# A change to a kernel

A Trainium2 kernel in raw Bass. Each change is traced through the code before it is run; then its result is given, and at the end why.

## The inputs

From the reference program:

~~~python
kernel_name = 'mk_rec_standalone_d1_rec_r8_ae1014'
_drawn_inputs = setup_inputs
def setup_inputs(seed: int=0):
    np.random.seed(seed)
    _w = jnp.asarray
    def _rec_inputs():
        import jax
        import jax.numpy as jnp
        _rk = jax.random.key(seed)
        r_x0 = -0.000520686 + 1.00062 * jax.random.normal(jax.random.fold_in(_rk, 1), (2048, 32, 32), jnp.float32)
        return r_x0
    r_x0 = _rec_inputs()
    def _L0_rec_setup():
        import jax, jax.numpy as jnp
        import numpy as np
        B, M, D = (256, 32, 32)
        H1, H2 = (128, 64)
        def _cin_layer(x0, x, kernel):
            m = x0.shape[1]
            h_prev = x.shape[1]
            W = kernel.reshape(m, h_prev, kernel.shape[1])
            return jnp.einsum('bmd,bhd,mho->bod', x0, x, W)
        key = jax.random.key(seed)
        ks = jax.random.split(key, 5)
        x0 = jax.random.normal(ks[0], (B, M, D), dtype=jnp.float32)
        k1 = jax.random.normal(ks[1], (M * M, M), dtype=jnp.float32) * 0.05
        k2 = jax.random.normal(ks[2], (M * M, H1), dtype=jnp.float32) * 0.05
        k3 = jax.random.normal(ks[3], (M * H1, H2), dtype=jnp.float32) * 0.05
        kf = jax.random.normal(ks[4], (M + H1 + H2, 1), dtype=jnp.float32) * 0.05
        return {'x0': x0, 'k1': k1, 'k2': k2, 'k3': k3, 'kf': kf}
    _L0_rec_all = _L0_rec_setup()
    _L0_rec_in = {k: v for k, v in _L0_rec_all.items() if k in ('k1', 'k2', 'k3', 'kf')}
    del _L0_rec_all
    return {'r_x0': r_x0, 'L0_rec_k1': _L0_rec_in['k1'], 'L0_rec_k2': _L0_rec_in['k2'], 'L0_rec_k3': _L0_rec_in['k3'], 'L0_rec_kf': _L0_rec_in['kf']}
def setup_inputs(seed=0):
    import zlib
    import numpy as np
    out = dict(_drawn_inputs(seed))
    spreads = {}
    factors = {}
    for name, (base, spread) in spreads.items():
        noise = np.random.default_rng([zlib.crc32(name.encode()), seed]).standard_normal(out[name].shape)
        drawn = base * np.exp(spread * noise) if base else spread * noise
        out[name] = jnp.asarray(drawn.astype(out[name].dtype))
    for name, factor in factors.items():
        out[name] = (out[name] * factor).astype(out[name].dtype)
    return out
~~~

## The kernel

This version passes the check below. Lines that stand in the diff are not repeated here, as marked.

~~~python
from contextlib import ExitStack
import numpy as np
import concourse.bass as bass
from concourse import mybir
F32 = mybir.dt.float32
BF16 = mybir.dt.bfloat16
ALU = mybir.AluOpType
ACT = mybir.ActivationFunctionType
AX = mybir.AxisListType
B, M, D = 2048, 32, 32
H1, H2 = 128, 64
G = M
Q = 4
P = Q * M
BLOCK = 4096
BLOCKS = B * D // BLOCK
CHUNK = 512
HALF = BLOCK // 2
PAIRS = HALF // CHUNK
PAIR = 2 * CHUNK
QUARTER = BLOCK // Q
# ... lines 22 to 48 stand in the diff
        def pb(name, shape):
            return ctx.enter_context(nc.psum_tensor(name, shape, F32))
        def sem(name):
            return ctx.enter_context(nc.semaphore(name))
        r0 = [sb(f"r0_{u}", [P, BLOCK]) for u in range(2)]
# ... lines 54 to 89 stand in the diff
        xs_in = [sem(f"xs_in{u}") for u in range(2)]
# ... lines 91 to 130 stand in the diff
            def load_x4(s, u):
# ... lines 132 to 153 stand in the diff
                    nxt = (u + 1) % 2
                    inner = not isinstance(k, int)
                    if inner or k + 1 < blocks:
                        sp.wait_ge(split_ready, k + 2)
                        sp.wait_ge(xs_free, k + 2)
                        place_parts(nxt)
                    if inner or k + 3 < blocks:
                        load_x4(k + 3, nxt)
                    if inner or k + 1 < blocks:
                        if not inner and k == 0:
                            sp.wait_ge(t_ready, 2)
                        wait(sp, products_ready, 3 * PAIRS * k)
                        load_r(k + 1, nxt)
                        wait(sp, acc_ready, PAIRS * k)
                        load_feat(k + 1, nxt)
            step(0)
            with sp.Fori(1, BLOCKS // 2 - 2) as it:
# ... lines 171 to 214 stand in the diff
                wait(act, xy_ready, g - 1)
                for half in range(2):
                    y = slice((2 * half + 1) * M, (2 * half + 2) * M)
                    x1 = slice(2 * half * M, (2 * half + 1) * M)
                    nc.scalar.activation(ysh[p][x1, :], acc[p][y, :], ACT.Identity, bias=kf1[y, :]
                                         ).then_inc(y_ready, 1)
            def step(it):
                for u in range(2):
                    k = 2 * it + u
                    for j in range(PAIRS):
                        g = PAIRS * k + j
                        p = j % 2
                        if j == 0:
# ... lines 228 to 243 stand in the diff
            step(0)
            with act.Fori(1, BLOCKS // 2 - 1) as it:
                step(it)
            step(BLOCKS // 2 - 1)
            for g in range(PAIRS * BLOCKS - 2, PAIRS * BLOCKS):
# ... lines 249 to 261 stand in the diff
                pool.wait_ge(mid_ready, n)
                nc.gpsimd.tensor_tensor(split[u][:, 2, :], low[u][:], split[u][:, 1, :], ALU.subtract
# ... lines 264 to 269 stand in the diff
                width = D // 2
                for n in range(LEVELS):
                    nc.gpsimd.tensor_tensor(tree[:, :, 0:width], src[:, :, 0:width], src[:, :, width:2 * width],
                                            ALU.add).then_inc(level, 1)
                    pool.wait_ge(level, LEVELS * k + n + 1)
                    src, width = tree, width // 2
                nc.gpsimd.tensor_tensor(sums[:, bass.ds(k * (PAIRS * BCH), PAIRS * BCH)], tree[:, :, 0], tree[:, :, 1],
                                        ALU.add).then_inc(sums_ready, 1)
                pool.wait_ge(sums_ready, k + 1)
            def step(it):
                for u in range(2):
                    k = 2 * it + u
                    if not isinstance(k, int) or k + 2 < BLOCKS:
                        split_low(u, k + 3)
                    if not isinstance(k, int) or k >= 1:
                        sum_over_d(k - 1, (u + 1) % 2)
            step(0)
# ... lines 287 to 297 stand in the diff
            dve.wait_ge(kf3_in, 16)
            dve.wait_ge(k3_in, 16)
            nc.vector.tensor_tensor(k3kf, k3s, kf3b[:].rearrange("h (one o) -> h one o", one=1)
# ... lines 301 to 349 stand in the diff
                        if not isinstance(g, int) or g >= 2:
# ... lines 351 to 404 stand in the diff
            for n in range(2):
# ... lines 406 to 418 stand in the diff
                    for j in range(PAIRS):
                        g = PAIRS * k + j
# ... lines 421 to 458 stand in the diff
~~~

## The check

Each version is built for the chip and then run in the instruction-level simulator with its race detector on. The run must end, and the outputs must be finite and agree with the reference within bounds. A version can fail by a data race, a semaphore race, a deadlock, NaN or inf, wrong values, a read of memory that it has not written, or a refusal by the build. The simulator fills memory that was never written with NaN and refuses most reads of bytes that still belong to an earlier tile. The race detector takes semaphore waits and drains, with what follows from them, as order. Queue order serves between TensorE's matmuls and transposes, except in the row-tile case below; on another engine it does not order a compute instruction's write after an earlier compute instruction's read, whatever the distance. It also counts as data races, when nothing orders them, two engines on one PSUM bank and 32-partition quadrant, reads included; two matmuls from different row tiles of one tiling mode into one bank and quadrant; and two Pool instructions in which different Q7 cores both read or both write the same 16 partitions, the cores being counted from each operand's start partition. A wait on an engine's compute instruction covers its earlier compute instructions. Most reads of SBUF or PSUM bytes last written under another tensor's name are refused, padding included.

## Change 1, to the kernel above

~~~diff
--- before.py
+++ after.py
@@ -22,27 +22,41 @@
 BCH = CHUNK // D
 PARTS = 3
 WRAP = 2 * M
-SHIFTS = [(0, 0), (1, 2), (18, 4), (4, 4)]
-ROWS = M + SHIFTS[1][0] + SHIFTS[1][1] * (Q - 1)
-TILES = [(0, 1), (0, 2), (1, 2), (0, 3)]
-SUM = 3
-def shift(n, q):
-    return SHIFTS[n][0] + SHIFTS[n][1] * q
+ZERO, A, B_, C = (0, 0), (9, 2), (6, 6), (7, 8)
+ROWS = M + A[0] + A[1] * (Q - 1)
+UV, UW, VW, WW = range(4)
+TILES = 4
+FIRST = {UV: (ZERO, A), UW: (ZERO, B_), VW: (A, C), WW: (B_, C)}
+SECOND = {UW: (ZERO, C), VW: (A, B_)}
+HALFWAY = slice((Q - 1) * M, P)
+def index(pair, q, i):
+    return tuple((i + first + step * q) % M for first, step in pair)
+def rows_of_tables():
+    orders = [[index(FIRST[t], q, i) for q in range(Q) for i in range(M)] for t in range(TILES)]
+    rows = [[a * M + c for a, c in o] for o in orders] + [[c * M + a for a, c in o] for o in orders]
+    return np.array(rows + [[(p % M) * (M + 1) for p in range(P)]])
 def selections():
-    r2 = np.zeros((PARTS, M, Q, M), np.float32)
-    both = np.zeros((PARTS, M, Q, M), np.float32)
+    pick = np.zeros((M, PARTS, Q, M), np.float32)
+    fold = np.zeros((Q, M, 2, M), np.float32)
+    home, fix = {}, np.zeros((P, 2, 2, P), np.float32)
     for q in range(Q):
         for i in range(M):
-            r2[:, (i + shift(2, q)) % M, q, i] += 1
-            both[:, i, q, i] += 1
-            both[:, (i + shift(3, q)) % M, q, i] += 1
-    fold = both[0].reshape(M, P).T
-    pick = np.stack([r2, both]).reshape(2, PARTS * M, P).transpose(1, 0, 2)
-    return np.ascontiguousarray(pick), np.ascontiguousarray(np.concatenate([fold, fold], 1))
+            for m in index((B_, C), q, i):
+                pick[m, :, q, i] += 1
+                fold[q, i, :, m] += 1
+            for n, t in enumerate((UV, WW)):
+                home[frozenset(index(FIRST[t], q, i))] = (n, q * M + i)
+    for source, t in enumerate((UW, VW)):
+        for q in range(Q):
+            for i in range(M):
+                n, row = home[frozenset(index(SECOND[t], q, i))]
+                fix[q * M + i, n, source, row] += 1
+    return (pick.reshape(PARTS * M, P),
+            np.concatenate([fix.reshape(P, 4 * P), fold.reshape(P, 2 * M)], axis=1))
 def wait(engine, semaphore, value):
     if not isinstance(value, int) or value > 0:
         engine.wait_ge(semaphore, value)
-def cin_kernel(nc, x_blk, k1, k2t, k3t, kf, pick, fold, out, t_tab, t0_tab):
+def cin_kernel(nc, x_blk, k1g, k2t, k3t, kf, pick, fixes, out, t_tab):
     with ExitStack() as ctx:
         def sb(name, shape, dt=F32):
             return ctx.enter_context(nc.sbuf_tensor(name, shape, dt))
@@ -54,36 +68,38 @@
         r1 = [sb(f"r1_{u}", [P, BLOCK]) for u in range(2)]
         x4 = [sb(f"x4_{u}", [P, QUARTER]) for u in range(2)]
         split = [sb(f"split_{u}", [P, PARTS, QUARTER], BF16) for u in range(2)]
-        xs = [sb(f"xs_{u}", [PARTS * M, BLOCK], BF16) for u in range(2)]
+        xs = [sb(f"xs_{u}", [M * PARTS, BLOCK], BF16) for u in range(2)]
         low = [sb(f"low_{u}", [P, QUARTER]) for u in range(2)]
         feat = [sb(f"feat_{u}", [P, HALF]) for u in range(2)]
         xy = [sb(f"xy_{u}", [3 * M, PAIRS * CHUNK]) for u in range(2)]
-        prod = [sb(f"prod_{p}", [P, len(TILES), PAIR]) for p in range(2)]
+        prod = [sb(f"prod_{p}", [P, TILES, PAIR]) for p in range(2)]
         ysh = [sb(f"ysh_{p}", [3 * M, CHUNK]) for p in range(2)]
         k3s = r0[1][:, 0:M * H2].rearrange("h (m o) -> h m o", o=H2)
         k3kf = r1[1][:, 0:M * H2].rearrange("h (m o) -> h m o", o=H2)
         k2s = r1[1][:, M * H2:M * H2 + M * G]
         kf3b = sb("kf3b", [H1, H2])
         vk = sb("vk", [H1, M + 1])
-        ts = sb("ts", [M + 1, M * G])
-        wl = sb("wl", [P, len(TILES), 2 * G])
-        wr = sb("wr", [P, len(TILES), 2 * G])
-        w = sb("w", [P, len(TILES), 2 * G])
-        wd = sb("wd", [2 * M, 2 * G])
+        ts = sb("ts", [M + 1, 2, M * G])
+        k1s = sb("k1s", [P, 2 * TILES + 1, G])
+        tl = sb("tl", [P, TILES, G])
+        tr = sb("tr", [P, TILES, G])
+        td = sb("td", [2 * M, G])
+        w = sb("w", [P, TILES, 2 * G])
         wf = sb("wf", [P, 4 * G])
         kf1 = sb("kf1", [P, 1])
-        pick32 = sb("pick32", [PARTS * M, 2, P])
-        picks = sb("picks", [PARTS * M, 2, P], BF16)
-        folds = sb("folds", [P, 2 * M])
+        pick32 = sb("pick32", [M * PARTS, P])
+        picks = sb("picks", [M * PARTS, P], BF16)
+        fixs = sb("fixs", [P, 4 * P + 2 * M])
         ones = sb("ones", [3 * M, 1])
         tree = sb("tree", [3 * M, PAIRS * BCH, D // 2])
         sums = sb("sums", [3 * M, BLOCKS * PAIRS * BCH])
         result = sb("result", [1, BLOCKS, 2, PAIRS * BCH])
         rot = [pb(f"rot_{p}", [P, PAIR]) for p in range(2)]
-        total = pb("total", [P, PAIR])
         acc = [pb(f"acc_{p}", [P, CHUNK]) for p in range(2)]
+        logit = [pb(f"logit_{h}", [2 * M, CHUNK]) for h in range(2)]
         k3_in, kf3_in, k2_in, kf2_in, kf1_in = (sem(n) for n in ("k3_in", "kf3_in", "k2_in", "kf2_in", "kf1_in"))
-        consts_in, k1_in = sem("consts_in"), sem("k1_in")
+        pick_in, fix_in, k1_in = sem("pick_in"), sem("fix_in"), sem("k1_in")
+        first_in = sem("first_in")
         t_out, t_in = sem("t_out"), sem("t_in")
         r_in = [sem(f"r_in{u}") for u in range(2)]
         x4_in = [sem(f"x4_in{u}") for u in range(2)]
@@ -91,40 +107,46 @@
         feat_in = [sem(f"feat_in{u}") for u in range(2)]
         stored = sem("stored")
         cleared, picks_ready, k3kf_ready, v_ready = sem("cleared"), sem("picks_ready"), sem("k3kf_ready"), sem("v_ready")
-        t_ready, ts_ready, w_ready, fold_ready, wf_ready = (
-            sem(n) for n in ("t_ready", "ts_ready", "w_ready", "fold_ready", "wf_ready"))
-        w_summed = sem("w_summed")
+        t_ready, ts_ready, w_ready, fix_ready, fixed, fold_ready, wf_ready = (
+            sem(n) for n in ("t_ready", "ts_ready", "w_ready", "fix_ready", "fixed", "fold_ready", "wf_ready"))
         high_ready, low_ready, mid_ready, split_ready = (
             sem(n) for n in ("high_ready", "low_ready", "mid_ready", "split_ready"))
         rot_ready = sem("rot_ready")
-        total_ready = sem("total_ready")
-        products_ready = sem("products_ready")
         xs_free = sem("xs_free")
         squares_ready = sem("squares_ready")
+        products_ready = sem("products_ready")
         feat_ready = sem("feat_ready")
         acc_ready = sem("acc_ready")
         y_ready = sem("y_ready")
         xy_ready = sem("xy_ready")
         level = sem("level")
         sums_ready = sem("sums_ready")
-        logits_ready, result_ready = sem("logits_ready"), sem("result_ready")
+        last_sums, logits_ready, result_ready = sem("last_sums"), sem("logits_ready"), sem("result_ready")
         LEVELS = 4
         block = ctx.enter_context(nc.Block())
         def x_rows(s, offset, pattern):
             return bass.AP(tensor=x_blk.tensor, offset=s * (ROWS * BLOCK) + offset, ap=pattern)
-        def table(tab, left, right, quadrants):
+        def table(left, right, quadrants=Q):
             (a, da), (c, dc) = left, right
-            return bass.AP(tensor=tab.tensor, offset=(a * WRAP + c) * G,
+            return bass.AP(tensor=t_tab.tensor, offset=(a * WRAP + c) * G,
                            ap=[[(da * WRAP + dc) * G, quadrants], [(WRAP + 1) * G, M], [1, G]])
-        def on_blocks(step):
-            return step(0), step, step
+        def part(r, j):
+            return r[:].rearrange("q (half j c) -> q half j c", half=2, c=CHUNK)[:, :, j, :]
+        LOGIT_PARTS = [(0, BLOCKS // 2), (BLOCKS // 2, BLOCKS - 1), (BLOCKS - 1, BLOCKS)]
+        def logit_place(s):
+            return M * (s // (BLOCKS // 2)), s % (BLOCKS // 2) * PAIRS * BCH
+        T_READS = 16 * (2 * TILES + 3)
         @block.sync
         def _(sp):
             def load_r(s, u):
                 sp.dma_start(r0[u][:], x_rows(s, 0, [[0, Q], [BLOCK, M], [1, BLOCK]])).then_inc(r_in[u], 16)
-                first, step = SHIFTS[1]
-                sp.dma_start(r1[u][:], x_rows(s, first * BLOCK, [[step * BLOCK, Q], [BLOCK, M], [1, BLOCK]])
+                sp.dma_start(r1[u][:], x_rows(s, A[0] * BLOCK, [[A[1] * BLOCK, Q], [BLOCK, M], [1, BLOCK]])
                              ).then_inc(r_in[u], 16)
+            def load_first(j):
+                for r, (first, step) in ((r0, ZERO), (r1, A)):
+                    sp.dma_start(part(r[0], j),
+                                 x_rows(0, first * BLOCK + j * CHUNK,
+                                        [[step * BLOCK, Q], [BLOCK, M], [HALF, 2], [1, CHUNK]])).then_inc(first_in, 16)
             def load_feat(s, u):
                 sp.dma_start(feat[u][2 * M:, :], x_rows(s, 0, [[HALF, 2], [BLOCK, M], [1, HALF]])
                              ).then_inc(feat_in[u], 16)
@@ -132,22 +154,24 @@
                 sp.dma_start(x4[u][:], x_rows(s, 0, [[QUARTER, Q], [BLOCK, M], [1, QUARTER]])
                              ).then_inc(x4_in[u], 16)
             def place_parts(u):
-                for part in range(PARTS):
-                    for c in range(Q):
-                        sp.dma_start(xs[u][part * M:(part + 1) * M, c * QUARTER:(c + 1) * QUARTER],
-                                     split[u][c * M:(c + 1) * M, part, :]).then_inc(xs_in[u], 16)
+                for c in range(Q):
+                    sp.dma_start(xs[u][:, c * QUARTER:(c + 1) * QUARTER], split[u][c * M:(c + 1) * M, :, :]
+                                 ).then_inc(xs_in[u], 16)
             sp.dma_start(kf3b[:], bass.AP(tensor=kf.tensor, offset=M + H1, ap=[[0, H1], [1, H2]])).then_inc(kf3_in, 16)
             sp.dma_start(k3s, k3t).then_inc(k3_in, 16)
-            sp.dma_start(vk[:, M:M + 1], kf[M:M + H1, :]).then_inc(kf2_in, 16)
+            load_x4(0, 0)
             sp.dma_start(k2s, k2t).then_inc(k2_in, 16)
-            load_x4(0, 0)
             load_x4(1, 1)
-            load_r(0, 0)
+            load_first(0)
             load_feat(0, 0)
             sp.wait_ge(split_ready, 1)
             sp.wait_ge(xs_free, 1)
             place_parts(0)
+            load_first(1)
             load_x4(2, 0)
+            sp.wait_ge(t_in, T_READS)
+            load_first(2)
+            load_first(3)
             def step(it, blocks=BLOCKS):
                 for u in range(2):
                     k = 2 * it + u
@@ -171,44 +195,46 @@
                 step(it)
             step(BLOCKS // 2 - 2)
             step(BLOCKS // 2 - 1)
+            flat_out, flat = out.rearrange("b one -> one b"), result[:].rearrange("one s h n -> one (s h n)")
+            most = (BLOCKS - 1) * 2 * PAIRS * BCH
             sp.wait_ge(result_ready, 4)
-            sp.dma_start(out.rearrange("b one -> one b"),
-                         result[:].rearrange("one s h n -> one (s h n)")).then_inc(stored, 16)
-            sp.wait_ge(stored, 16)
+            sp.dma_start(flat_out[:, 0:most], flat[:, 0:most]).then_inc(stored, 16)
+            sp.wait_ge(result_ready, 6)
+            sp.dma_start(flat_out[:, most:], flat[:, most:]).then_inc(stored, 16)
+            sp.wait_ge(stored, 32)
         @block.scalar
         def _(act):
-            act.dma_start(pick32[:], pick).then_inc(consts_in, 16)
-            act.dma_start(folds[:], fold).then_inc(consts_in, 16)
+            act.dma_start(vk[:, M:M + 1], kf[M:M + H1, :]).then_inc(kf2_in, 16)
+            act.dma_start(pick32[:], pick).then_inc(pick_in, 16)
+            act.dma_start(fixs[:], fixes).then_inc(fix_in, 16)
+            act.dma_start(k1s[:], k1g).then_inc(k1_in, 16)
             for half in range(2):
                 act.dma_start(kf1[(2 * half + 1) * M:(2 * half + 2) * M, :], kf[0:M, :]).then_inc(kf1_in, 16)
-            def high(u, n):
-                act.wait_ge(x4_in[u], 16 * (n // 2 + 1) if isinstance(n, int) else n)
+            def high(u):
                 nc.scalar.activation(split[u][:, 0, :], x4[u][:], ACT.Copy).then_inc(high_ready, 1)
             def mid(u):
                 nc.scalar.activation(split[u][:, 1, :], low[u][:], ACT.Copy).then_inc(mid_ready, 1)
-            for n in range(2):
-                act.wait_ge(x4_in[n], 16)
-                nc.scalar.activation(split[n][:, 0, :], x4[n][:], ACT.Copy).then_inc(high_ready, 1)
-                act.wait_ge(low_ready, n + 1)
-                mid(n)
-            act.wait_ge(ts_ready, 2)
-            for i in range(2):
-                for j in range(2):
-                    act.dma_start(t_tab[i * M:(i + 1) * M, j * M:(j + 1) * M, :],
-                                  ts[0:M, :].rearrange("p (m g) -> p m g", g=G)).then_inc(t_out, 16)
-            act.dma_start(t0_tab.rearrange("(one m) g -> one (m g)", one=1), ts[M:M + 1, :]).then_inc(t_out, 16)
-            act.wait_ge(k1_in, 16 * 10)
-            act.wait_ge(t_out, 16 * 5)
-            for t, (left, right) in enumerate(TILES):
-                short = t == SUM
-                act.dma_start(wl[:, t, G:], table(t_tab, SHIFTS[left], SHIFTS[right], Q)).then_inc(t_in, 16)
-                n = Q - 1 if short else Q
-                act.dma_start(wr[0:n * M, t, G:], table(t_tab, SHIFTS[right], SHIFTS[left], n)).then_inc(t_in, 16)
-            act.wait_ge(cleared, 2)
-            for half in range(2):
-                act.dma_start(wd[half * M:(half + 1) * M, G:], table(t_tab, (0, 0), (0, 0), 1)).then_inc(t_in, 16)
-                act.dma_start(wf[(2 + half) * M:(3 + half) * M, (2 * half + 1) * G:(2 * half + 2) * G],
-                              t0_tab).then_inc(t_in, 16)
+            act.wait_ge(x4_in[0], 16)
+            high(0)
+            act.wait_ge(x4_in[1], 16)
+            high(1)
+            act.wait_ge(low_ready, 1)
+            mid(0)
+            act.wait_ge(t_ready, 2)
+            for copy in range(2):
+                nc.scalar.copy(ts[:, copy, CHUNK:], rot[0][0:M + 1, CHUNK:]).then_inc(ts_ready, 1)
+            act.wait_ge(ts_ready, 4)
+            whole = t_tab.rearrange("p m g -> p (m g)")
+            both = ts[:].rearrange("p copy n -> p (copy n)")
+            act.dma_start(whole[0:M, :], both[0:M, :]).then_inc(t_out, 16)
+            act.dma_start(whole[M:2 * M + 1, :], both).then_inc(t_out, 16)
+            act.wait_ge(low_ready, 2)
+            mid(1)
+            act.wait_ge(t_out, 32)
+            for t in (UW, VW, UV, WW):
+                left, right = FIRST[t]
+                act.dma_start(tl[:, t, :], table(left, right)).then_inc(t_in, 16)
+                act.dma_start(tr[:, t, :], table(right, left)).then_inc(t_in, 16)
             act.wait_ge(kf1_in, 32)
             def shift_y(g, p):
                 act.wait_ge(acc_ready, g + 1)
@@ -228,16 +254,16 @@
                             act.wait_ge(feat_in[u], 16 * it + 16)
                             nc.scalar.activation(feat[u][0:2 * M, :], feat[u][2 * M:, :], ACT.Square
                                                  ).then_inc(feat_ready, 1)
-                        act.wait_ge(total_ready, g + 1)
+                        act.wait_ge(rot_ready, g + 1)
                         wait(act, acc_ready, g - 1)
-                        nc.scalar.activation(prod[p][:, SUM, :], total[:], ACT.Square).then_inc(squares_ready, 1)
+                        nc.scalar.activation(prod[p][:, WW, :], rot[p][:], ACT.Square).then_inc(squares_ready, 1)
                         if not isinstance(g, int) or g >= 2:
                             shift_y(g - 2, p)
                         if not isinstance(k, int) or k + 2 < BLOCKS:
                             if j == 0:
                                 act.wait_ge(x4_in[u], 16 * it + 32)
-                                act.wait_ge(xs_in[u], 16 * PARTS * Q * (it + 1))
-                                nc.scalar.activation(split[u][:, 0, :], x4[u][:], ACT.Copy).then_inc(high_ready, 1)
+                                act.wait_ge(xs_in[u], 16 * Q * (it + 1))
+                                high(u)
                             if j == 2:
                                 act.wait_ge(low_ready, k + 3)
                                 mid(u)
@@ -249,13 +275,6 @@
                 shift_y(g, g % 2)
         @block.gpsimd
         def _(pool):
-            pool.wait_ge(cleared, 2)
-            for t, (left, right) in enumerate(TILES):
-                pool.dma_start(wl[:, t, 0:G], table(k1, SHIFTS[left], SHIFTS[right], Q)).then_inc(k1_in, 16)
-                n = Q - 1 if t == SUM else Q
-                pool.dma_start(wr[0:n * M, t, 0:G], table(k1, SHIFTS[right], SHIFTS[left], n)).then_inc(k1_in, 16)
-            for half in range(2):
-                pool.dma_start(wd[half * M:(half + 1) * M, 0:G], table(k1, (0, 0), (0, 0), 1)).then_inc(k1_in, 16)
             def split_low(u, n):
                 pool.wait_ge(high_ready, n)
                 nc.gpsimd.tensor_tensor(low[u][:], x4[u][:], split[u][:, 0, :], ALU.subtract).then_inc(low_ready, 1)
@@ -264,6 +283,13 @@
                                         ).then_inc(split_ready, 1)
             split_low(0, 1)
             split_low(1, 2)
+            pool.wait_ge(t_out, 32)
+            pool.dma_start(td[:], bass.AP(tensor=t_tab.tensor, offset=0, ap=[[0, 2], [(WRAP + 1) * G, M], [1, G]])
+                           ).then_inc(t_in, 16)
+            pool.wait_ge(cleared, 1)
+            for half in range(2):
+                pool.dma_start(wf[(2 + half) * M:(3 + half) * M, (2 * half + 1) * G:(2 * half + 2) * G],
+                               t_tab[2 * M, 0:M, :]).then_inc(t_in, 16)
             def sum_over_d(k, u):
                 pool.wait_ge(xy_ready, PAIRS * k + PAIRS)
                 src = xy[u][:].rearrange("p (b d) -> p b d", d=D)
@@ -287,11 +313,9 @@
             with pool.Fori(1, BLOCKS // 2 - 1) as it:
                 step(it)
             step(BLOCKS // 2 - 1)
-            sum_over_d(BLOCKS - 1, 1)
         @block.vector
         def _(dve):
             nc.vector.memset(wf[:], 0.0).then_inc(cleared, 1)
-            nc.vector.memset(wr[(Q - 1) * M:, SUM, :], 0.0).then_inc(cleared, 1)
             nc.vector.memset(ones[:], 1.0).then_inc(xs_free, 2)
             for p in range(2):
                 nc.vector.memset(ysh[p][M:2 * M, :], 0.0).then_inc(cleared, 1)
@@ -301,49 +325,73 @@
                                     .to_broadcast([H1, M, H2]), ALU.mult).then_inc(k3kf_ready, 1)
             dve.wait_ge(k3kf_ready, 1)
             nc.vector.tensor_reduce(vk[:, 0:M], k3kf, AX.X, ALU.add).then_inc(v_ready, 1)
-            dve.wait_ge(consts_in, 32)
+            dve.wait_ge(pick_in, 16)
             nc.vector.tensor_copy(picks[:], pick32[:]).then_inc(picks_ready, 1)
-            for n in range(2):
-                dve.wait_ge(t_ready, n + 1)
-                nc.vector.tensor_copy(ts[:, n * CHUNK:(n + 1) * CHUNK], rot[0][0:M + 1, n * CHUNK:(n + 1) * CHUNK]
-                                      ).then_inc(ts_ready, 1)
+            dve.wait_ge(t_ready, 1)
+            for copy in range(2):
+                nc.vector.tensor_copy(ts[:, copy, 0:CHUNK], rot[0][0:M + 1, 0:CHUNK]).then_inc(ts_ready, 1)
             def products(g, j, p, u):
-                dve.wait_ge(rot_ready, g + 1)
                 wait(dve, acc_ready, g - 1)
-                def part(r):
-                    return r[:].rearrange("q (half j c) -> q half j c", half=2, c=CHUNK)[:, :, j, :]
                 def halves(a):
                     return a.rearrange("q (half c) -> q half c", half=2)
-                nc.vector.tensor_tensor(halves(prod[p][:, 1, :]), halves(rot[p][:]), part(r0[u]), ALU.mult
+                nc.vector.tensor_tensor(halves(prod[p][:, UV, :]), part(r0[u], j), part(r1[u], j), ALU.mult
                                         ).then_inc(products_ready, 1)
-                nc.vector.tensor_tensor(halves(prod[p][:, 2, :]), halves(rot[p][:]), part(r1[u]), ALU.mult
+                dve.wait_ge(squares_ready, g + 1)
+                nc.vector.tensor_tensor(halves(prod[p][:, UW, :]), halves(rot[p][:]), part(r0[u], j), ALU.mult
                                         ).then_inc(products_ready, 1)
-                nc.vector.tensor_tensor(halves(prod[p][:, 0, :]), part(r0[u]), part(r1[u]), ALU.mult
+                nc.vector.tensor_tensor(halves(prod[p][:, VW, :]), halves(rot[p][:]), part(r1[u], j), ALU.mult
                                         ).then_inc(products_ready, 1)
             def multiply_xy(g, j, p, u):
                 dve.wait_ge(y_ready, 2 * g + 2)
                 nc.vector.tensor_tensor(xy[u][:, j * CHUNK:(j + 1) * CHUNK], acc[p][0:3 * M, :], ysh[p][:], ALU.mult
                                         ).then_inc(xy_ready, 1)
+            def sum_last(j):
+                g = PAIRS * (BLOCKS - 1) + j
+                at = g * BCH
+                dve.wait_ge(xy_ready, g + 1)
+                nc.vector.tensor_reduce(sums[:, at:at + BCH],
+                                        xy[1][:, j * CHUNK:(j + 1) * CHUNK].rearrange("p (b d) -> p b d", d=D),
+                                        AX.X, ALU.add).then_inc(last_sums, 1)
+            def copy_logits(n):
+                s0, s1 = LOGIT_PARTS[n]
+                row, at = logit_place(s0)
+                dve.wait_ge(logits_ready, 2 * n + 2)
+                for half in range(2):
+                    nc.vector.tensor_copy(
+                        result[:, s0:s1, half, :],
+                        logit[half][row:row + 1, at:at + (s1 - s0) * PAIRS * BCH].rearrange(
+                            "one (s n) -> one s n", n=PAIRS * BCH)).then_inc(result_ready, 1)
             def weights():
-                dve.wait_ge(t_in, 16 * 12)
-                dve.wait_ge(k1_in, 16 * 10)
-                nc.vector.tensor_tensor(w[:, 0:SUM, :], wl[:, 0:SUM, :], wr[:, 0:SUM, :], ALU.add).then_inc(w_ready, 1)
-                nc.vector.tensor_tensor(wl[:, SUM, :], wl[:, SUM, :], wr[:, SUM, :], ALU.add).then_inc(w_summed, 1)
-                dve.wait_ge(w_summed, 1)
-                nc.vector.tensor_scalar(w[:, SUM, :], wl[:, SUM, :], 0.5, None, ALU.mult).then_inc(w_ready, 1)
+                dve.wait_ge(k1_in, 16)
+                nc.vector.tensor_tensor(w[:, :, 0:G], k1s[:, 0:TILES, :], k1s[:, TILES:2 * TILES, :], ALU.add
+                                        ).then_inc(w_ready, 1)
+                dve.wait_ge(t_in, T_READS)
+                nc.vector.tensor_tensor(w[:, :, G:], tl[:], tr[:], ALU.add).then_inc(w_ready, 1)
+                dve.wait_ge(w_ready, 2)
+                nc.vector.tensor_copy(w[HALFWAY, VW, 0:G], k1s[HALFWAY, VW, :]).then_inc(w_ready, 1)
+                nc.vector.tensor_copy(w[HALFWAY, VW, G:], tl[HALFWAY, VW, :]).then_inc(w_ready, 1)
+                for n, t in enumerate((UV, WW)):
+                    dve.wait_ge(fix_ready, n + 1)
+                    nc.vector.tensor_tensor(w[:, t, :], w[:, t, :], acc[n][:, 0:2 * G], ALU.subtract
+                                            ).then_inc(fixed, 1)
+                dve.wait_ge(fixed, 2)
+                nc.vector.tensor_scalar(w[:, WW, :], w[:, WW, :], 0.5, None, ALU.mult).then_inc(fixed, 1)
                 dve.wait_ge(fold_ready, 1)
                 for half in range(2):
                     rows = slice(half * M, (half + 1) * M)
-                    nc.vector.tensor_tensor(wf[rows, 2 * half * G:(2 * half + 2) * G], wd[rows, :],
-                                            acc[0][rows, 0:2 * G], ALU.subtract).then_inc(wf_ready, 1)
+                    for n, given in enumerate((k1s[rows, 2 * TILES, :], td[rows, :])):
+                        nc.vector.tensor_tensor(wf[rows, (2 * half + n) * G:(2 * half + n + 1) * G], given,
+                                                acc[0][rows, n * G:(n + 1) * G], ALU.subtract).then_inc(wf_ready, 1)
             def step(it):
                 for u in range(2):
                     k = 2 * it + u
                     for j in range(PAIRS):
                         g = PAIRS * k + j
                         p = j % 2
-                        if j == 0:
-                            dve.wait_ge(r_in[u], 32 * it + 32)
+                        if isinstance(k, int) and k == 0:
+                            dve.wait_ge(first_in, 32 * j + 32)
+                        elif j == 0:
+                            dve.wait_ge(r_in[u], 32 * it + 32 * u)
                         products(g, j, p, u)
                         if isinstance(g, int) and g == 1:
                             weights()
@@ -351,54 +399,55 @@
                             if j == 2:
                                 wait(dve, sums_ready, k - 1)
                             multiply_xy(g - 2, (j - 2) % PAIRS, p, u if j >= 2 else (u + 1) % 2)
+                        if isinstance(k, int) and k == BLOCKS - 1 and j >= 2:
+                            sum_last(j - 2)
+                        if isinstance(k, int) and k == BLOCKS - 1 and j == 2:
+                            copy_logits(0)
             step(0)
             with dve.Fori(1, BLOCKS // 2 - 1) as it:
                 step(it)
             step(BLOCKS // 2 - 1)
-            for g in range(PAIRS * BLOCKS - 2, PAIRS * BLOCKS):
-                multiply_xy(g, g % PAIRS, g % 2, (BLOCKS - 1) % 2)
-            dve.wait_ge(logits_ready, 4)
-            for half in range(2):
-                for n in range(2):
-                    nc.vector.tensor_copy(
-                        result[:, n * BLOCKS // 2:(n + 1) * BLOCKS // 2, half, :],
-                        rot[half][0:1, n * CHUNK:(n + 1) * CHUNK].rearrange("one (s n) -> one s n", s=BLOCKS // 2)
-                    ).then_inc(result_ready, 1)
+            for j in range(PAIRS - 2, PAIRS):
+                multiply_xy(PAIRS * (BLOCKS - 1) + j, j, j % 2, (BLOCKS - 1) % 2)
+                sum_last(j)
+                copy_logits(j - 1)
         @block.tensor
         def _(pe):
             def chunks(j):
                 return [slice(half * HALF + j * CHUNK, half * HALF + (j + 1) * CHUNK) for half in range(2)]
             def rotate(g, j, p, u, it):
                 if j == 0:
-                    pe.wait_ge(xs_in[u], 16 * PARTS * Q * (it + 1))
-                wait(pe, products_ready, 3 * (g - 2) + 2)
+                    pe.wait_ge(xs_in[u], 16 * Q * (it + 1))
+                wait(pe, products_ready, 3 * (g - 2) + 3)
                 for half, c in enumerate(chunks(j)):
-                    mm = nc.tensor.matmul(rot[p][:, half * CHUNK:(half + 1) * CHUNK], picks[:, 0, :], xs[u][:, c],
+                    mm = nc.tensor.matmul(rot[p][:, half * CHUNK:(half + 1) * CHUNK], picks[:], xs[u][:, c],
                                           start=True, stop=True)
                 mm.then_inc(rot_ready, 1)
-                wait(pe, squares_ready, g)
-                for half, c in enumerate(chunks(j)):
-                    mm = nc.tensor.matmul(total[:, half * CHUNK:(half + 1) * CHUNK], picks[:, 1, :], xs[u][:, c],
-                                          start=True, stop=True)
-                mm.then_inc(total_ready, 1)
             def contract(g, k, j, p, u):
-                if j == 0:
-                    pe.wait_ge(feat_ready, k + 1)
                 wait(pe, xy_ready, g - 1)
-                mm = nc.tensor.matmul(acc[p][:], wf[:], feat[u][:, j * CHUNK:(j + 1) * CHUNK], start=True,
-                                      stop=False, skip_group_check=True)
-                if j == PAIRS - 2:
-                    mm.then_inc(xs_free, 1)
-                for n, t in enumerate((1, 2, 0, SUM)):
-                    if t == SUM:
+                for t in (UV, UW, VW, WW):
+                    if t == WW:
                         pe.wait_ge(squares_ready, g + 1)
                     else:
-                        pe.wait_ge(products_ready, 3 * g + n + 1)
+                        pe.wait_ge(products_ready, 3 * g + t + 1)
                     for half in range(2):
                         mm = nc.tensor.matmul(acc[p][2 * half * M:(2 * half + 2) * M, :], w[:, t, :],
                                               prod[p][:, t, half * CHUNK:(half + 1) * CHUNK],
-                                              start=False, stop=(t == SUM), skip_group_check=True)
-                mm.then_inc(acc_ready, 1)
+                                              start=(t == UV), stop=False, skip_group_check=True)
+                    if t == UV and j == PAIRS - 2:
+                        mm.then_inc(xs_free, 1)
+                if j == 0:
+                    pe.wait_ge(feat_ready, k + 1)
+                nc.tensor.matmul(acc[p][:], wf[:], feat[u][:, j * CHUNK:(j + 1) * CHUNK], start=False,
+                                 stop=True, skip_group_check=True).then_inc(acc_ready, 1)
+            def logits(n):
+                s0, s1 = LOGIT_PARTS[n]
+                row, at = logit_place(s0)
+                for half in range(2):
+                    rows = slice(2 * half * M, (2 * half + 1) * M)
+                    nc.tensor.matmul(logit[half][row:row + 1, at:at + (s1 - s0) * PAIRS * BCH], ones[rows, :],
+                                     sums[rows, s0 * PAIRS * BCH:s1 * PAIRS * BCH], start=True, stop=True
+                                     ).then_inc(logits_ready, 1)
             pe.wait_ge(v_ready, 1)
             pe.wait_ge(kf2_in, 16)
             pe.wait_ge(k2_in, 16)
@@ -406,13 +455,21 @@
                 nc.tensor.matmul(rot[0][0:M + 1, n * CHUNK:(n + 1) * CHUNK], vk[:], k2s[:, n * CHUNK:(n + 1) * CHUNK],
                                  start=True, stop=True).then_inc(t_ready, 1)
             pe.wait_ge(picks_ready, 1)
-            pe.wait_ge(ts_ready, 2)
+            pe.wait_ge(ts_ready, 4)
             rotate(0, 0, 0, 0, 0)
             rotate(1, 1, 1, 0, 0)
-            pe.wait_ge(w_ready, 2)
-            nc.tensor.matmul(acc[0][0:2 * M, 0:2 * G], folds[:], w[:, SUM, :], start=True, stop=True
+            pe.wait_ge(w_ready, 4)
+            pe.wait_ge(fix_in, 16)
+            for n in range(2):
+                for source, t in enumerate((UW, VW)):
+                    at = (2 * n + source) * P
+                    mm = nc.tensor.matmul(acc[n][:, 0:2 * G], fixs[:, at:at + P], w[:, t, :],
+                                          start=(source == 0), stop=(source == 1))
+                mm.then_inc(fix_ready, 1)
+            pe.wait_ge(fixed, 3)
+            nc.tensor.matmul(acc[0][0:2 * M, 0:2 * G], fixs[:, 4 * P:], w[:, WW, :], start=True, stop=True
                              ).then_inc(fold_ready, 1)
-            pe.wait_ge(wf_ready, 2)
+            pe.wait_ge(wf_ready, 4)
             def step(it):
                 for u in range(2):
                     k = 2 * it + u
@@ -421,38 +478,38 @@
                         nj, nu = (j + 1) % PAIRS, (u + (j + 1) // PAIRS) % 2
                         if not isinstance(g, int) or 0 < g and g + 1 < PAIRS * BLOCKS:
                             rotate(g + 1, nj, nj % 2, nu, it + (u + (j + 1) // PAIRS) // 2)
+                        if isinstance(k, int) and k == BLOCKS - 1:
+                            if j == 0:
+                                pe.wait_ge(sums_ready, BLOCKS // 2)
+                                logits(0)
+                            if j == PAIRS - 1:
+                                pe.wait_ge(sums_ready, BLOCKS - 1)
+                                logits(1)
                         contract(g, k, j, j % 2, u)
             step(0)
             with pe.Fori(1, BLOCKS // 2 - 1) as it:
                 step(it)
             step(BLOCKS // 2 - 1)
-            pe.wait_ge(sums_ready, BLOCKS)
-            for half in range(2):
-                rows = slice(2 * half * M, (2 * half + 1) * M)
-                for n in range(2):
-                    nc.tensor.matmul(rot[half][0:1, n * CHUNK:(n + 1) * CHUNK], ones[rows, :],
-                                     sums[rows, n * CHUNK:(n + 1) * CHUNK], start=True, stop=True
-                                     ).then_inc(logits_ready, 1)
+            pe.wait_ge(last_sums, PAIRS)
+            logits(2)
 def kernel(r_x0, L0_rec_k1, L0_rec_k2, L0_rec_k3, L0_rec_kf):
     import concourse.bacc as bacc
     from concourse.bass_utils import run_bass_kernel_spmd
     x = np.asarray(r_x0).transpose(1, 0, 2).reshape(M, BLOCKS, BLOCK).transpose(1, 0, 2)
-    k1 = np.asarray(L0_rec_k1).reshape(M, M, G)
-    pick, fold = selections()
+    pick, fixes = selections()
     arrays = {
         "x_blk": np.ascontiguousarray(np.concatenate([x, x[:, :ROWS - M]], axis=1)),
-        "k1_tab": np.ascontiguousarray(np.tile(k1, (2, 2, 1))),
+        "k1g": np.ascontiguousarray(np.asarray(L0_rec_k1)[rows_of_tables()].transpose(1, 0, 2)),
         "k2t": np.ascontiguousarray(np.asarray(L0_rec_k2).T),
         "k3t": np.ascontiguousarray(np.asarray(L0_rec_k3).reshape(M, H1, H2).transpose(1, 0, 2)),
         "kf": np.ascontiguousarray(L0_rec_kf),
         "pick": pick,
-        "fold": fold,
+        "fixes": fixes,
     }
     nc = bacc.Bacc("TRN2", target_bir_lowering=False, num_devices=1)
     ins = [nc.dram_tensor(n, a.shape, mybir.dt.from_np(a.dtype), kind="ExternalInput").ap()
            for n, a in arrays.items()]
     out = nc.dram_tensor("logit", (B, 1), F32, kind="ExternalOutput").ap()
-    t_tab = nc.dram_tensor("t_tab", (WRAP, WRAP, G), F32, kind="Internal").ap()
-    t0_tab = nc.dram_tensor("t0_tab", (M, G), F32, kind="Internal").ap()
-    cin_kernel(nc, *ins, out, t_tab, t0_tab)
+    t_tab = nc.dram_tensor("t_tab", (WRAP + 1, WRAP, G), F32, kind="Internal").ap()
+    cin_kernel(nc, *ins, out, t_tab)
     return run_bass_kernel_spmd(nc, [arrays], core_ids=[0]).results[0]["logit"]
~~~

### Trace

1. The hunks in order.
- Constants and `selections`: new shifts A, B_, C, tiles UV, UW, VW, WW, one `pick` with rows ordered 3m+part, and `fixes`.
- Buffers: `xs` row order, `ts` doubled, `k1s`/`tl`/`tr`/`td`/`fixs` in, `wl`/`wr`/`wd`/`folds` out. In PSUM, `total` leaves and `logit[0..1]` enters.
- Semaphores: `pick_in`, `fix_in`, `first_in`, `fix_ready`, `fixed`, `last_sums` in; `consts_in`, `total_ready`, `w_summed` out.
- SP: block 0 comes in four `load_first(j)`; `place_parts` is four DMAs; the store is split in two.
- ACT: `ts` upper half, `t_tab` writes and reads, squares from `rot`.
- Pool: `td`, two `wf` DMAs, last sum removed.
- DVE: new product order, weights, `sum_last`, `copy_logits`.
- PE: one rotation, fix matmuls, `wf` last, logits in three parts.
- Host: `k1g`, `fixes`, a 65-row `t_tab`.

2. Algebra. UV differences are 9, 11, 13, 15. UW first gives 6, 12, 14, 8; VW first gives 2, 4, 10, 16; WW gives 1, 3, 5, 7. All sixteen appear once. Second terms are UW 7, 15, 9, 1 and VW 3, 1, 5, 9, all odd, so `home` has every key. Difference 16 sits at q=3, where each pair occurs twice; the `HALFWAY` copies keep one side only. WW is halved after its fix, and the fold takes the halved rows, matching the B²+C² terms. ROWS is 47 and 15 rows are appended. The values hold.

3. SBUF per partition. r 65536, x4 8192, split 12288, xs 16384, low 8192, feat 16384, xy 16384, prod 32768, ysh 4096: 180224. The rest: kf3b 256, vk 132, ts 8192, k1s 1152, tl and tr 1024, td 128, w 1024, wf 512, kf1 4, pick32 512, picks 256, fixs 2304, ones 4, tree 4096, sums 4096, result 8192: 31884. The total is 212108. The Trainium skill's SBUF page gives 224 KiB less 16 KiB, about 208 KiB. About 700 bytes remain, enough for padding the few odd sizes. PSUM is rot 4 banks, acc 2, logit 2: exactly 8.

4. `place_parts`: source `[32, 3, 1024]`, destination `[96, 1024]`, equal counts; source partitions come from dim 0. Destination row is 3m+part, as in `pick`. Four DMAs give 64 per block, and both ACT and PE wait `16 * Q * (it + 1)`. Closed.

5. `t_tab`. DVE copies bank 0 of `rot[0]` after `t_ready` 1; ACT copies bank 1 after `t_ready` 2. PE waits `ts_ready` 4 before rotating. The two writes fill rows 0-31 and 32-64 and both count to `t_out` 32 before any read. Reads on `t_in`: eight from ACT, three from Pool, 11×16=176=`T_READS`. DVE and SP wait the full 176, so no partial wait exists there. `cleared` 1 is DVE's first increment, the memset of `wf`. Closed.

6. Does SP's wait on `t_in` make a cycle? ACT reaches its table reads after `low_ready` 2; Pool reaches `td` after both `split_low` calls, needing mid(0) and mid(1). Neither needs `load_first(2)`. No cycle.

7. Weights. `w_ready` reaches 2, then the two copies make 4; PE waits 4 and `fix_in`. Fix matmuls write `acc[0]` and `acc[1]`; DVE subtracts after `fix_ready` n+1, in `w[:, UV]` and `w[:, WW]`, which those matmuls do not read. `fixed` 3 precedes the fold, `wf_ready` 4 precedes contracting. Every weight is written before its first read.

8. `rot[p]` has two readers. ACT squares it, then DVE waits `squares_ready` g+1 before UW and VW. PE waits `3 * (g - 2) + 3` before rewriting: for g=2 that is 3, covering VW of pair 0 and, through it, the square. No two engines meet in the bank.

9. `contract`. UV has start=True for each 64-row half, clearing its own quadrants; `wf` then adds over all 128 rows. Products count UV 3g+1, UW 3g+2, VW 3g+3, matching t=0,1,2. `xs_free` follows rotate(3) of the block. Holds.

10. The tail. Logit parts are blocks 0-7 in row 0, 8-14 in row 32 at columns 0:448, 15 in row 32 at 448:512. Does `logits(2)` meet `copy_logits(1)` in one bank and quadrant? PE waits `last_sums` 4, whose last increment comes from `sum_last(3)`, after `copy_logits(1)` on DVE; a wait covers earlier instructions. Pool makes `sums_ready` 15, PE waits 8 and 15. `result_ready` reaches 4, then 6. Each logit bank takes one row tile. Closed.

11. `r_in` for later blocks: k=1 waits 32 on `r_in[1]`, k=2 waits 32 on `r_in[0]`, k=3 waits 64. Block 0 never increments `r_in[0]`. Counts agree, and `load_r(2, 0)` waits products 12.

12. `first_in`. Each `load_first(j)` issues two DMAs with +16, on one semaphore, and DVE waits `32 * j + 32`: 32, 64, 96, 128. Does anything make part 0 land before part 1 is issued? Between them SP waits only `split_ready` 1 and `xs_free` 1, which come from the x4 path and a memset; neither waits on `first_in`. So four increments of 16 can be outstanding while DVE waits for 32, and two belong to part 1. Between `load_first(2)` and `load_first(3)` nothing stands at all, so the wait for 96 can be met by one DMA of each part. `t_in` before them says nothing about `first_in` either.

13. Can queue order close this? The DMA page of the Trainium skill says completion is not FIFO per issuing engine, and that two in-flight DMAs sharing a semaphore can let a wait for the earlier pass early. DVE's `products(0)` could then read `r0[0]` or `r1[0]` before its DMA lands. The DMA semaphores `xs_in`, `t_in` and `t_out` are waited for in whole groups; this one is waited for in parts.

14. Weighing: the arithmetic, space, banks and progress all close, with space the thinnest of them. The standing fault is `first_in`, where the waits at 32, 64 and 96 can be met by increments of different DMAs. The unordered data read is its consequence, so the forecast is a semaphore race report at the first block.

Verdict before the run: it fails with a semaphore race (chance of passing: 22 in 100).

### Result

The version failed with a semaphore race.

~~~text
SemaphoreRace: SP (I-66) increments semaphore 108:first_in from 32 to 48 and is not ordered after DVE (I-646)'s wait for it >= 32, which can be met by SP (I-57) (incremented it to 16), SP (I-58) (incremented it to 32) and also by SP (I-58) (incremented it to 32) and this update: on hardware the wait may pass after either.
~~~

## Trying a fix

Step 12 found it. I-57 and I-58 are the DMAs of load_first(0); I-66, which takes first_in from 32 to 48, belongs to load_first(1), issued without order after DVE I-646's wait for 32. Each part needs its own semaphore, waited for at its full count.

~~~diff
--- before.py
+++ after.py
@@ -100,5 +100,5 @@
         k3_in, kf3_in, k2_in, kf2_in, kf1_in = (sem(n) for n in ("k3_in", "kf3_in", "k2_in", "kf2_in", "kf1_in"))
         pick_in, fix_in, k1_in = sem("pick_in"), sem("fix_in"), sem("k1_in")
-        first_in = sem("first_in")
+        first_in = [sem(f"first_in{j}") for j in range(PAIRS)]
         t_out, t_in = sem("t_out"), sem("t_in")
         r_in = [sem(f"r_in{u}") for u in range(2)]
@@ -147,5 +147,5 @@
                     sp.dma_start(part(r[0], j),
                                  x_rows(0, first * BLOCK + j * CHUNK,
-                                        [[step * BLOCK, Q], [BLOCK, M], [HALF, 2], [1, CHUNK]])).then_inc(first_in, 16)
+                                        [[step * BLOCK, Q], [BLOCK, M], [HALF, 2], [1, CHUNK]])).then_inc(first_in[j], 16)
             def load_feat(s, u):
                 sp.dma_start(feat[u][2 * M:, :], x_rows(s, 0, [[HALF, 2], [BLOCK, M], [1, HALF]])
@@ -390,5 +390,5 @@
                         p = j % 2
                         if isinstance(k, int) and k == 0:
-                            dve.wait_ge(first_in, 32 * j + 32)
+                            dve.wait_ge(first_in[j], 32)
                         elif j == 0:
                             dve.wait_ge(r_in[u], 32 * it + 32 * u)
~~~

Each first_in[j] receives exactly two increments of 16 and is waited for at 32, so no foreign increment can satisfy a wait. The parts stay in flight together as the change intended. Three more semaphores are needed, with no SBUF or PSUM space. The r_in, xs_in, t_in and stored counts close on a recount. What remains is a second fault hidden behind this early stop, most likely in the weights or the tail. Chance of passing: 84 in 100.

The patched version stopped with an error in the simulator.

~~~text
RuntimeError: Attempt to update semaphore #113 t_in in software dma but it must start at 0 and instead its value is 16
~~~

### A second try, on top of the first

The first race is gone; a fault it hid now shows. Semaphore 113, t_in, serves DMAs of two issuing engines. After t_out 32, ACT issues its eight tl and tr reads on it, and Pool issues td and two wf DMAs on it. One ACT read had already made it 16 when Pool's first software DMA came, and such a DMA requires 0 at its first use. The change set this off by moving td and wf from ACT to Pool while keeping t_in; before, Pool's DMAs had k1_in to themselves. The repair must give Pool's three DMAs a semaphore of their own, td_in, counted to 48. ACT's eight then make t_in 128, so T_READS falls to 16 * 2 * TILES, and DVE and SP wait for both. Moving the DMAs back to ACT would undo the move.

~~~diff
--- before.py
+++ after.py
@@ -101,5 +101,5 @@
         pick_in, fix_in, k1_in = sem("pick_in"), sem("fix_in"), sem("k1_in")
         first_in = [sem(f"first_in{j}") for j in range(PAIRS)]
-        t_out, t_in = sem("t_out"), sem("t_in")
+        t_out, t_in, td_in = sem("t_out"), sem("t_in"), sem("td_in")
         r_in = [sem(f"r_in{u}") for u in range(2)]
         x4_in = [sem(f"x4_in{u}") for u in range(2)]
@@ -136,5 +136,6 @@
         def logit_place(s):
             return M * (s // (BLOCKS // 2)), s % (BLOCKS // 2) * PAIRS * BCH
-        T_READS = 16 * (2 * TILES + 3)
+        T_READS = 16 * 2 * TILES
+        TD_READS = 16 * 3
         @block.sync
         def _(sp):
@@ -171,4 +172,5 @@
             load_x4(2, 0)
             sp.wait_ge(t_in, T_READS)
+            sp.wait_ge(td_in, TD_READS)
             load_first(2)
             load_first(3)
@@ -286,9 +288,9 @@
             pool.wait_ge(t_out, 32)
             pool.dma_start(td[:], bass.AP(tensor=t_tab.tensor, offset=0, ap=[[0, 2], [(WRAP + 1) * G, M], [1, G]])
-                           ).then_inc(t_in, 16)
+                           ).then_inc(td_in, 16)
             pool.wait_ge(cleared, 1)
             for half in range(2):
                 pool.dma_start(wf[(2 + half) * M:(3 + half) * M, (2 * half + 1) * G:(2 * half + 2) * G],
-                               t_tab[2 * M, 0:M, :]).then_inc(t_in, 16)
+                               t_tab[2 * M, 0:M, :]).then_inc(td_in, 16)
             def sum_over_d(k, u):
                 pool.wait_ge(xy_ready, PAIRS * k + PAIRS)
@@ -367,4 +369,5 @@
                                         ).then_inc(w_ready, 1)
                 dve.wait_ge(t_in, T_READS)
+                dve.wait_ge(td_in, TD_READS)
                 nc.vector.tensor_tensor(w[:, :, G:], tl[:], tr[:], ALU.add).then_inc(w_ready, 1)
                 dve.wait_ge(w_ready, 2)
~~~

Only Pool's DMAs touch td_in, so it is 0 at their first use, and only ACT's eight reads touch t_in. Both are waited for in full, at 48 and 128, so no partial wait appears. The new SP wait makes no cycle, since Pool's DMAs need only t_out, cleared and the first two splits. The run stopped during the preparation, so the steady loop and the tail are still untried; they carry the remaining risk. Chance of passing: 84 in 100.

The patched version passed the check.

The run confirms both splits in the simulator: each `first_in[j]` is waited for in full, and `td_in` carries Pool's DMAs alone. It was not run on a chip. The patch cures both faults and keeps the four-part load, with no overlap given up, since SP already waited for all eleven reads. "Each part needs its own semaphore" and "must give" go too far: order between the increments, or another issuing engine, would also serve.

## Why change 1 failed

The rule for `first_in` stands in the message and in the Trainium skill's DMA page: completion is not FIFO per issuing engine, so a wait can pass early when two in-flight DMAs share a semaphore. Before the change, block 0 came through `load_r(0, 0)`, whose two DMAs were waited for together on `r_in[0]`.

The second fault has its own rule, which the second message gives: a semaphore that a software DMA updates must start at 0. The same page says to dedicate one semaphore, which must be 0 at the first DMA use, and that a DMA issued from GpSimd is the software kind. Before the change only Pool's DMAs used `k1_in` and only DMAs from ACT used `t_in`, so neither was shared across the two kinds.

The shared `first_in` could do harm on a chip too: `products(0, ...)` could read `r0[0]` or `r1[0]` before its DMA has landed. The page reports stale reads of this kind on trn2. This kernel's harm on a chip is not run.

The trace in hindsight. Steps 12 and 13 decided the first fault: they found no wait tied to `first_in` between the `load_first` calls and closed the appeal to queue order with the DMA page. The trace named no second fault. Step 5 counted eight reads from ACT and three from Pool on `t_in`, and that total stands at 11×16=176, but its "Closed" did not ask whether a semaphore shared by the two issuing engines is at 0 when Pool's first DMA comes. The first race stopped the run before this could show. Other numbers stand on a recount: 180224 + 31884 = 212108 bytes against about 212,800, and `r_in` waits of 32, 32 and 64. The patched version passed with the weights' arithmetic, the buffers, `contract` and the logit tail left as the change wrote them, which supports steps 2, 3, 9 and 10 in the simulator.

To carry over. When a load is cut into parts that share one DMA semaphore, check for each partial wait whether a later part's increment is ordered after that wait, or after the increments that the wait counts; if it is ordered after neither, it may stand in for one still owed. When DMAs move to another engine, check also that a semaphore used by software DMAs is still at 0 at their first use, which a correct total does not show.
